# A change to a kernel

A Trainium2 kernel in raw Bass. Each change is traced through the code before it is run; then its result is given, and at the end why.

## The inputs

The reference program's inputs, by name, type and shape:

~~~text
r_dense_features: float32 [2048, 128]
ids: int32 [2048, 26]
tbl_0: float32 [12500, 128]
tbl_1: float32 [12500, 128]
tbl_2: float32 [1250, 128]
tbl_3: float32 [125000, 128]
tbl_4: float32 [12500, 128]
tbl_5: float32 [12500, 128]
tbl_6: float32 [1250, 128]
tbl_7: float32 [12500, 128]
tbl_8: float32 [1000, 128]
tbl_9: float32 [1000, 128]
tbl_10: float32 [1000, 128]
tbl_11: float32 [1000, 128]
tbl_12: float32 [12500, 128]
tbl_13: float32 [1250, 128]
tbl_14: float32 [12500, 128]
tbl_15: float32 [1000, 128]
tbl_16: float32 [1000, 128]
tbl_17: float32 [1000, 128]
tbl_18: float32 [1000, 128]
tbl_19: float32 [1000, 128]
tbl_20: float32 [12500, 128]
tbl_21: float32 [12500, 128]
tbl_22: float32 [1250, 128]
tbl_23: float32 [1000, 128]
tbl_24: float32 [1000, 128]
tbl_25: float32 [1000, 128]
W_top1: float32 [607, 512]
b_top1: float32 [512]
W_top2: float32 [512, 256]
b_top2: float32 [256]
W_top3: float32 [256, 1]
~~~

## The kernel

This version passes the check below.

~~~python
import numpy as np
import concourse.bass as bass
from concourse import mybir
from contextlib import ExitStack
P = 128
D = 128
TABLES = 26
FEATURES = TABLES + 1
LOOKED = [8, 9, 10, 11, 15, 16, 17, 18, 19, 23]
GATHERED = [k for k in range(TABLES) if k not in LOOKED]
ORDER = [0] + [1 + k for k in LOOKED] + [1 + k for k in GATHERED]
LOOKS = len(LOOKED)
LOOK_PAIRS = LOOKS // 2
ID_SLOTS = 5
AHEAD = 6
FIRST_GATHERED = 1 + LOOKS
PARTS = 8
UNIT_OF = 4
UNITS = len(GATHERED) // UNIT_OF
N = 256
TILES = N // P
TURNS = TILES * UNITS
ROW = 32
QUADS = P // ROW
IN_QUAD = N // QUADS
STEPS = 4
IN_STEP = IN_QUAD // STEPS
BLOCK = P // QUADS
RAWS = 3
SPREAD = 112
SHIFTS = (FEATURES - 1) // 2
CHUNK_I = 9
CHUNKS = FEATURES // CHUNK_I
CHUNK_ROWS = CHUNK_I * SHIFTS
WIDTH = FEATURES + SHIFTS
BANK = 512
H1 = 512
H2 = 256
L1 = H1 // P
L2 = H2 // P
def build(nc, dense_t, index_t, look_rows_t, tables, w1_dense, w1_pairs, b1, w2, b2, w3, y):
    fp32, fp32r, int32, int16 = mybir.dt.float32, mybir.dt.float32r, mybir.dt.int32, mybir.dt.int16
    ALU = mybir.AluOpType
    ACT = mybir.ActivationFunctionType
    batch = dense_t.shape[1]
    groups = batch // N
    table_rows = tables[LOOKED[0]].shape[0] // PARTS
    assert batch % N == 0 and all(tables[k].shape[0] == table_rows * PARTS for k in LOOKED)
    assert SPREAD < table_rows <= P and LOOKS % 2 == 0 and len(GATHERED) % UNIT_OF == 0 and FEATURES <= ROW
    assert TURNS == 8 and STEPS == 4 and LOOKS == 10 and AHEAD == 6 and groups > 3
    ctx = ExitStack()
    with ctx:
        def sbuf(name, shape, dt=fp32):
            return ctx.enter_context(nc.sbuf_tensor(name, shape, dt))
        def psum(name, shape):
            return ctx.enter_context(nc.psum_tensor(name, shape, fp32))
        def sem(name):
            return ctx.enter_context(nc.semaphore(name))
        table_high = sbuf("table_high", [P, LOOKS, PARTS, D], fp32r)
        table_low = sbuf("table_low", [P, LOOKS, PARTS, D], fp32r)
        match = [sbuf(f"match{b}", [P, PARTS, N], fp32r) for b in range(2)]
        look_ids = [sbuf(f"look_ids{b}", [P, 2, N], int16) for b in range(ID_SLOTS)]
        row_number = sbuf("row_number", [P, PARTS], int32)
        turned = [sbuf(f"turned{b}", [D, N * FEATURES + ROW - FEATURES]) for b in range(2)]
        rows = [sbuf(f"rows{b}", [P, len(GATHERED), D]) for b in range(2)]
        index = sbuf("index", [P, groups * TILES, len(GATHERED)], int32)
        grams = sbuf("grams", [P, FEATURES, IN_QUAD])
        pairs = sbuf("pairs", [P, 2, CHUNKS, N])
        hidden1 = sbuf("hidden1", [P, L1, N])
        hidden2 = sbuf("hidden2", [P, L2, N])
        dense = sbuf("dense", [D, batch])
        w1_dense_sum = sbuf("w1_dense_sum", [D, H1])
        w1_pairs_sb = sbuf("w1_pairs_sb", [P, CHUNKS, H1])
        w2_sb = sbuf("w2_sb", [P, L1, H2])
        w3_sb = sbuf("w3_sb", [P, L2])
        b1_sb = sbuf("b1_sb", [P, L1])
        b2_sb = sbuf("b2_sb", [P, L2])
        identity = sbuf("identity", [P, P])
        y_row = sbuf("y_row", [1, 2, N])
        raw = [place.rearrange("p a b -> p (a b)")[0:table_rows, 0:PARTS * D]
               for place in (grams[:], pairs[:].rearrange("p h c n -> p (h c) n"), hidden1[:])]
        w1_dense_second = hidden2[:].rearrange("p a b -> p (a b)")
        by_sample = [turned[b][:, 0:N * FEATURES].rearrange("d (n f) -> d n f", f=FEATURES) for b in range(2)]
        scratch = nc.dram_tensor("scratch", (QUADS, ROW, WIDTH, IN_QUAD), fp32).ap()
        look_ps = [psum(f"look_ps{b}", [P, 2, N]) for b in range(2)]
        mid_ps = [psum(f"mid_ps{b}", [P, BANK]) for b in range(3)]
        layer_ps = [psum(f"layer_ps{b}", [P, 2, N]) for b in range(2)]
        row_number_ps = psum("row_number_ps", [P, PARTS])
        first_index_in = sem("first_index_in")
        index_in = sem("index_in")
        look_ids_in = [sem(f"look_ids_in{b}") for b in range(ID_SLOTS)]
        raw_in = [sem(f"raw_in{b}") for b in range(RAWS)]
        dense_in = sem("dense_in")
        dense_rest_in = sem("dense_rest_in")
        w1_dense_in = sem("w1_dense_in")
        weights_in = sem("weights_in")
        gathered = [[sem(f"gathered{b}_{u}") for u in range(UNITS)] for b in range(2)]
        zeroed = sem("zeroed")
        identity_made = sem("identity_made")
        row_numbers_made = sem("row_numbers_made")
        row_numbers_copied = sem("row_numbers_copied")
        pads_zeroed = sem("pads_zeroed")
        tables_high = sem("tables_high")
        tables_split = sem("tables_split")
        weights_summed = sem("weights_summed")
        match_ready = sem("match_ready")
        look_done = sem("look_done")
        looked = sem("looked")
        dense_put = sem("dense_put")
        turn_done = sem("turn_done")
        gram_done = sem("gram_done")
        mid_out = sem("mid_out")
        scratch_in = sem("scratch_in")
        pairs_in = sem("pairs_in")
        last_chunk_in = sem("last_chunk_in")
        layer1_done = sem("layer1_done")
        hidden1_ready = sem("hidden1_ready")
        layer2_done = sem("layer2_done")
        hidden2_ready = sem("hidden2_ready")
        layer3_done = sem("layer3_done")
        y_copied = sem("y_copied")
        y_stored = [sem(f"y_stored{b}") for b in range(2)]
        SCRATCH_DMAS = 2 * 16
        PAIRS_DMAS = CHUNKS * QUADS * 16
        WEIGHT_DMAS = 5 * 16
        def after(eng, sem, count):
            if count > 0:
                eng.wait_ge(sem, count)
        def look_number(g, r):
            if g == 0:
                return 2 * r if r < AHEAD else AHEAD + r
            if g == 1 and r < AHEAD:
                return 2 * r + 1
            return LOOKS * g + r
        def pair_number(g, q):
            if g == 0:
                return 2 * q if q < AHEAD // 2 else AHEAD // 2 + q
            if g == 1 and q < AHEAD // 2:
                return 2 * q + 1
            return LOOK_PAIRS * g + q
        def pair_end(number):
            if number < AHEAD:
                return look_number(number % 2, number // 2 * 2 + 1) + 1
            return 2 * number + 2
        PERIOD = TURNS + STEPS
        def turn_number(g, k):
            if g == 0:
                return k
            first = TURNS + PERIOD * (g - 1)
            if k >= STEPS and g + 1 == groups:
                return first + (10, 11, 12, 13)[k - STEPS]
            return first + (2 * k + 1 if k < STEPS else k + STEPS)
        def gram_number(g, k):
            first = TURNS + PERIOD * g
            if g + 1 == groups:
                return first - PERIOD + (8, 9, 14, 15)[k]
            return first + 2 * k
        block = ctx.enter_context(nc.Block())
        def load_pairs(eng, g, c, signal):
            for s in range(QUADS):
                first = s * ROW * WIDTH + c * CHUNK_I * (WIDTH + 1) + 1
                skewed = bass.AP(scratch.tensor, first * IN_QUAD,
                                 [[(WIDTH + 1) * IN_QUAD, CHUNK_I], [IN_QUAD, SHIFTS], [1, IN_QUAD]])
                eng.dma_start(pairs[0:CHUNK_ROWS, g % 2, c, s * IN_QUAD:(s + 1) * IN_QUAD], skewed).then_inc(signal, 16)
        @block.sync
        def _(sp):
            def load_look_ids(g, q):
                number = pair_number(g, q)
                b = number % ID_SLOTS
                if number >= ID_SLOTS:
                    sp.wait_ge(match_ready, pair_end(number - ID_SLOTS))
                sp.dma_start(look_ids[b][:].rearrange("p r n -> p (r n)"),
                             look_rows_t[number:number + 1, :].broadcast_to([P, 2 * N])).then_inc(look_ids_in[b], 16)
            def load_raw(r):
                b = r % RAWS
                rows_of = tables[LOOKED[r]].rearrange("(p c) d -> p (c d)", c=PARTS)
                after(sp, tables_split, r - RAWS + 1)
                sp.dma_start(raw[b][0:SPREAD], rows_of[0:SPREAD]).then_inc(raw_in[b], 16)
                sp.dma_start(raw[b][SPREAD:table_rows], rows_of[SPREAD:table_rows]).then_inc(raw_in[b], 16)
            def repack(g):
                sp.wait_ge(mid_out, gram_number(g, STEPS - 1) + 1)
                after(sp, pairs_in, PAIRS_DMAS * g)
                flat = scratch.rearrange("s i j x -> (s i) j x")
                sp.dma_start(flat[:, 0:FEATURES], grams[:]).then_inc(scratch_in, 16)
                sp.dma_start(flat[:, FEATURES:WIDTH], grams[:, 0:SHIFTS]).then_inc(scratch_in, 16)
                sp.wait_ge(scratch_in, SCRATCH_DMAS * (g + 1))
                after(sp, layer1_done, 2 * (g - 1))
                for c in range(CHUNKS if g + 1 < groups else CHUNKS - 1):
                    load_pairs(sp, g, c, pairs_in)
            def store_y(g):
                sp.wait_ge(y_copied, g + 1)
                sp.dma_start(y[:, g * N:(g + 1) * N], y_row[:, g % 2, :]).then_inc(y_stored[g % 2], 16)
            load_raw(0)
            load_look_ids(0, 0)
            load_look_ids(1, 0)
            load_raw(1)
            load_raw(2)
            load_look_ids(0, 1)
            load_look_ids(1, 1)
            load_look_ids(0, 2)
            load_raw(3)
            load_raw(4)
            load_look_ids(1, 2)
            load_look_ids(0, 3)
            load_raw(5)
            load_raw(6)
            load_look_ids(0, 4)
            load_raw(7)
            load_look_ids(1, 3)
            load_raw(8)
            load_look_ids(1, 4)
            load_raw(9)
            sp.dma_start(dense[:, 0:N], dense_t[:, 0:N]).then_inc(dense_in, 16)
            sp.wait_ge(gram_done, 1)
            load_look_ids(2, 0)
            sp.dma_start(dense[:, N:], dense_t[:, N:]).then_inc(dense_rest_in, 16)
            load_look_ids(2, 1)
            sp.dma_start(w1_dense_sum[:], w1_dense[:, 0, :]).then_inc(w1_dense_in, 16)
            sp.dma_start(w1_dense_second, w1_dense[:, 1, :]).then_inc(w1_dense_in, 16)
            load_look_ids(2, 2)
            sp.dma_start(w1_pairs_sb[0:CHUNK_ROWS], w1_pairs).then_inc(weights_in, 16)
            sp.dma_start(b1_sb[:], b1).then_inc(weights_in, 16)
            sp.dma_start(w2_sb[:], w2).then_inc(weights_in, 16)
            sp.dma_start(b2_sb[:], b2).then_inc(weights_in, 16)
            sp.dma_start(w3_sb[:], w3).then_inc(weights_in, 16)
            for g in range(1, groups):
                if g + 1 < groups:
                    load_look_ids(g + 1, 3)
                repack(g - 1)
                if g + 1 < groups:
                    load_look_ids(g + 1, 4)
                if g >= 2 and g + 1 < groups:
                    store_y(g - 2)
                if g + 2 < groups:
                    for q in range(AHEAD // 2):
                        load_look_ids(g + 2, q)
            repack(groups - 1)
            store_y(groups - 3)
            store_y(groups - 2)
            store_y(groups - 1)
            for b in range(2):
                sp.wait_ge(y_stored[b], 16 * (groups // 2))
        @block.gpsimd
        def _(pool):
            nc.gpsimd.iota(row_number[:], pattern=[[1, PARTS]], base=0,
                           channel_multiplier=PARTS).then_inc(row_numbers_made, 1)
            nc.gpsimd.memset(identity[:], 0.0).then_inc(zeroed, 1)
            pool.wait_ge(zeroed, 1)
            nc.gpsimd.affine_select(out=identity[:], in_=identity[:], compare_op=ALU.not_equal, fill=1.0,
                                    base=0, pattern=[[-1, P]], channel_multiplier=1).then_inc(identity_made, 1)
            pool.wait_ge(first_index_in, 16)
            for j in range(groups * TILES):
                if j == 1:
                    pool.wait_ge(index_in, 16)
                for u in range(UNITS):
                    after(pool, turn_done, UNITS * (j - 2) + u + 1)
                    for n in range(UNIT_OF):
                        at = u * UNIT_OF + n
                        pool.indirect_dma_start(
                            out=rows[j % 2][:, at, :], out_offset=None, in_=tables[GATHERED[at]],
                            in_offset=bass.IndirectOffsetOnAxis(ap=index[:, j, at:at + 1], axis=0),
                        ).then_inc(gathered[j % 2][u], 16)
            pool.wait_ge(scratch_in, SCRATCH_DMAS * groups)
            pool.wait_ge(layer1_done, 2 * (groups - 2))
            load_pairs(pool, groups - 1, CHUNKS - 1, last_chunk_in)
        @block.tensor
        def _(pe):
            def look(g, r):
                number, pair = look_number(g, r), pair_number(g, r // 2)
                if g == 0:
                    pe.wait_ge(tables_split, r + 1)
                after(pe, looked, pair - 1)
                pe.wait_ge(match_ready, number + 1)
                for c in range(PARTS):
                    for part in (table_high, table_low):
                        last = nc.tensor.matmul(look_ps[pair % 2][:, r % 2, :], part[0:table_rows, r, c, :],
                                                match[number % 2][0:table_rows, c, :],
                                                start=(c == 0 and part is table_high),
                                                stop=(c == PARTS - 1 and part is table_low))
                last.then_inc(look_done, 1)
            def turn(g, k):
                j, u = g * TILES + k // UNITS, k % UNITS
                number = turn_number(g, k)
                after(pe, mid_out, number - 2)
                pe.wait_ge(gathered[j % 2][u], 16 * UNIT_OF * (j // 2 + 1))
                for n in range(UNIT_OF):
                    last = nc.tensor.transpose(mid_ps[number % 3][:, n * P:(n + 1) * P],
                                               rows[j % 2][:, u * UNIT_OF + n, :], identity[:])
                last.then_inc(turn_done, 1)
            def gram(g, k):
                number = gram_number(g, k)
                if k == 0:
                    pe.wait_ge(mid_out, turn_number(g, TURNS - 1 if g + 1 < groups else UNITS - 1) + 1)
                    pe.wait_ge(looked, pair_number(g, LOOK_PAIRS - 1) + 1)
                    pe.wait_ge(dense_put, g + 1)
                if k == STEPS // TILES and g + 1 == groups:
                    pe.wait_ge(mid_out, turn_number(g, TURNS - 1) + 1)
                after(pe, mid_out, number - 2)
                for i in range(IN_STEP):
                    for s in range(QUADS):
                        x = k * IN_STEP + i
                        n = (x // BLOCK * P + s * BLOCK + x % BLOCK) * FEATURES
                        last = nc.tensor.matmul(
                            mid_ps[number % 3][s * ROW:(s + 1) * ROW, i * FEATURES:(i + 1) * FEATURES],
                            turned[g % 2][:, n:n + ROW], turned[g % 2][:, n:n + FEATURES], start=True, stop=True)
                last.then_inc(gram_done, 1)
            def layer1(g, o):
                if o == 0 and g + 1 < groups:
                    pe.wait_ge(pairs_in, PAIRS_DMAS * (g + 1))
                if o == 0 and g + 1 == groups:
                    pe.wait_ge(pairs_in, PAIRS_DMAS * (g + 1) - QUADS * 16)
                    pe.wait_ge(last_chunk_in, QUADS * 16)
                if o == 2:
                    after(pe, y_copied, g)
                nc.tensor.matmul(layer_ps[o // 2][:, o % 2, :], w1_dense_sum[:, o * P:(o + 1) * P],
                                 dense[:, g * N:(g + 1) * N], start=True, stop=False)
                for c in range(CHUNKS):
                    last = nc.tensor.matmul(layer_ps[o // 2][:, o % 2, :], w1_pairs_sb[0:CHUNK_ROWS, c, o * P:(o + 1) * P],
                                            pairs[0:CHUNK_ROWS, g % 2, c, :], start=False, stop=(c == CHUNKS - 1))
                if o % 2 == 1:
                    last.then_inc(layer1_done, 1)
            def layer2(g):
                pe.wait_ge(hidden1_ready, L1 * (g + 1))
                for o in range(L2):
                    for c in range(L1):
                        last = nc.tensor.matmul(layer_ps[0][:, o, :], w2_sb[:, c, o * P:(o + 1) * P], hidden1[:, c, :],
                                                start=(c == 0), stop=(c == L1 - 1))
                last.then_inc(layer2_done, 1)
            def layer3(g):
                pe.wait_ge(hidden2_ready, L2 * (g + 1))
                for c in range(L2):
                    last = nc.tensor.matmul(layer_ps[1][0:1, 0, :], w3_sb[:, c:c + 1], hidden2[:, c, :],
                                            start=(c == 0), stop=(c == L2 - 1))
                last.then_inc(layer3_done, 1)
            pe.wait_ge(identity_made, 1)
            pe.wait_ge(pads_zeroed, 2)
            for r in range(AHEAD):
                look(0, r)
                look(1, r)
                if r > 0:
                    turn(0, r - 1)
            look(0, 6)
            turn(0, 5)
            look(0, 7)
            turn(0, 6)
            look(0, 8)
            turn(0, 7)
            look(0, 9)
            pe.wait_ge(dense_in, 16)
            for g in range(1, groups - 1):
                if g == 2:
                    pe.wait_ge(dense_rest_in, 16)
                    pe.wait_ge(weights_summed, 1)
                    pe.wait_ge(weights_in, WEIGHT_DMAS)
                gram(g - 1, 0)
                turn(g, 0)
                look(g, 6)
                if g >= 2:
                    layer1(g - 2, 0)
                    layer1(g - 2, 1)
                gram(g - 1, 1)
                turn(g, 1)
                look(g, 7)
                if g >= 2:
                    layer1(g - 2, 2)
                    layer1(g - 2, 3)
                gram(g - 1, 2)
                turn(g, 2)
                look(g, 8)
                if g >= 2:
                    layer2(g - 2)
                gram(g - 1, 3)
                turn(g, 3)
                look(g, 9)
                if g >= 2:
                    layer3(g - 2)
                turn(g, 4)
                look(g + 1, 0)
                look(g + 1, 1)
                turn(g, 5)
                look(g + 1, 2)
                turn(g, 6)
                look(g + 1, 3)
                turn(g, 7)
                look(g + 1, 4)
                look(g + 1, 5)
            g = groups - 1
            for k in range(STEPS):
                gram(g - 1, k)
                turn(g, k)
                look(g, AHEAD + k)
            layer1(g - 2, 0)
            layer1(g - 2, 1)
            gram(g, 0)
            layer1(g - 2, 2)
            gram(g, 1)
            turn(g, 4)
            turn(g, 5)
            turn(g, 6)
            turn(g, 7)
            layer1(g - 2, 3)
            gram(g, 2)
            layer2(g - 2)
            gram(g, 3)
            layer3(g - 2)
            for g in (groups - 2, groups - 1):
                for o in range(L1):
                    layer1(g, o)
                layer2(g)
                layer3(g)
        @block.vector
        def _(dve):
            def matches(g, r):
                number, pair = look_number(g, r), pair_number(g, r // 2)
                b = pair % ID_SLOTS
                if r % 2 == 0:
                    dve.wait_ge(look_ids_in[b], 16 * (pair // ID_SLOTS + 1))
                after(dve, look_done, number - 1)
                shape = [table_rows, PARTS, N]
                nc.vector.tensor_tensor(
                    match[number % 2][0:table_rows],
                    look_ids[b][0:table_rows, r % 2].unsqueeze(1).broadcast_to(shape),
                    row_number_ps[0:table_rows].unsqueeze(2).broadcast_to(shape),
                    ALU.is_equal).then_inc(match_ready, 1)
            def split_low(r):
                dve.wait_ge(tables_high, r + 1)
                nc.vector.tensor_tensor(table_low[0:table_rows, r].rearrange("p c d -> p (c d)"), raw[r % RAWS],
                                        table_high[0:table_rows, r].bitcast(fp32).rearrange("p c d -> p (c d)"),
                                        ALU.subtract).then_inc(tables_split, 1)
            dve.wait_ge(row_numbers_made, 1)
            nc.vector.tensor_copy(row_number_ps[:], row_number[:]).then_inc(row_numbers_copied, 1)
            for b in range(2):
                nc.vector.memset(turned[b][:, N * FEATURES:], 0.0).then_inc(pads_zeroed, 1)
            dve.wait_ge(row_numbers_copied, 1)
            for r in range(LOOKS):
                matches(0, r)
                split_low(r)
                if r < AHEAD:
                    matches(1, r)
            for r in range(AHEAD, LOOKS):
                matches(1, r)
            dve.wait_ge(w1_dense_in, 2 * 16)
            nc.vector.tensor_tensor(w1_dense_sum[:], w1_dense_sum[:], w1_dense_second, ALU.add).then_inc(weights_summed, 1)
            for g in range(2, groups):
                for r in range(LOOKS):
                    matches(g, r)
        @block.scalar
        def _(act):
            def split_high(r):
                act.wait_ge(raw_in[r % RAWS], 2 * 16 * (r // RAWS + 1))
                nc.scalar.copy(table_high[0:table_rows, r].rearrange("p c d -> p (c d)"),
                               raw[r % RAWS]).then_inc(tables_high, 1)
            def take_look(g, pair):
                number = pair_number(g, pair)
                act.wait_ge(look_done, pair_end(number))
                nc.scalar.copy(by_sample[g % 2][:, :, 1 + 2 * pair:3 + 2 * pair],
                               look_ps[number % 2][:].rearrange("d f n -> d n f")).then_inc(looked, 1)
            def take_turned(g, k):
                tile, u = k // UNITS, k % UNITS
                act.wait_ge(turn_done, TURNS * g + k + 1)
                first = FIRST_GATHERED + u * UNIT_OF
                nc.scalar.copy(by_sample[g % 2][:, tile * P:(tile + 1) * P, first:first + UNIT_OF],
                               mid_ps[turn_number(g, k) % 3][:].rearrange("d (f x) -> d x f", f=UNIT_OF)).then_inc(mid_out, 1)
            def put_dense(g):
                nc.scalar.copy(by_sample[g % 2][:, :, 0].rearrange("d (t s x) -> d s t x", t=TILES, s=QUADS),
                               dense[:, g * N:(g + 1) * N].rearrange("d (s t x) -> d s t x", t=TILES, s=QUADS)).then_inc(
                                   dense_put, 1)
            def take_gram(g, k):
                act.wait_ge(gram_done, STEPS * g + k + 1)
                if k == 0:
                    after(act, scratch_in, SCRATCH_DMAS * g)
                nc.scalar.copy(grams[:, :, k * IN_STEP:(k + 1) * IN_STEP],
                               mid_ps[gram_number(g, k) % 3][:, 0:IN_STEP * FEATURES].rearrange(
                                   "p (x j) -> p j x", j=FEATURES)).then_inc(mid_out, 1)
            def relu1(g, half):
                act.wait_ge(layer1_done, 2 * g + half + 1)
                for o in (2 * half, 2 * half + 1):
                    nc.scalar.activation(hidden1[:, o, :], layer_ps[half][:, o % 2, :], ACT.Relu,
                                         bias=b1_sb[:, o:o + 1]).then_inc(hidden1_ready, 1)
            def relu2(g):
                act.wait_ge(layer2_done, g + 1)
                for o in range(L2):
                    nc.scalar.activation(hidden2[:, o, :], layer_ps[0][:, o, :], ACT.Relu,
                                         bias=b2_sb[:, o:o + 1]).then_inc(hidden2_ready, 1)
            def copy_y(g):
                act.wait_ge(layer3_done, g + 1)
                after(act, y_stored[g % 2], 16 * (g // 2))
                nc.scalar.copy(y_row[:, g % 2, :], layer_ps[1][0:1, 0, :]).then_inc(y_copied, 1)
            nc.scalar.dma_start(index[:, 0], index_t[:, 0:len(GATHERED)]).then_inc(first_index_in, 16)
            nc.scalar.dma_start(index[:, 1:].rearrange("p a b -> p (a b)"),
                                index_t[:, len(GATHERED):]).then_inc(index_in, 16)
            for r in range(RAWS):
                split_high(r)
            for r in range(AHEAD):
                if r % 2 == 1:
                    take_look(0, r // 2)
                    take_look(1, r // 2)
                split_high(r + RAWS)
                if r > 0:
                    take_turned(0, r - 1)
            split_high(9)
            take_turned(0, 5)
            take_look(0, 3)
            take_turned(0, 6)
            take_turned(0, 7)
            take_look(0, 4)
            act.wait_ge(dense_in, 16)
            put_dense(0)
            act.wait_ge(tables_split, LOOKS)
            for g in range(1, groups - 1):
                if g == 2:
                    act.wait_ge(weights_summed, 1)
                    act.wait_ge(weights_in, WEIGHT_DMAS)
                take_gram(g - 1, 0)
                take_turned(g, 0)
                if g >= 2:
                    relu1(g - 2, 0)
                take_gram(g - 1, 1)
                take_turned(g, 1)
                take_look(g, 3)
                if g >= 2:
                    relu1(g - 2, 1)
                take_gram(g - 1, 2)
                take_turned(g, 2)
                if g >= 2:
                    relu2(g - 2)
                take_gram(g - 1, 3)
                take_turned(g, 3)
                take_look(g, 4)
                if g >= 2:
                    copy_y(g - 2)
                take_turned(g, 4)
                take_look(g + 1, 0)
                take_turned(g, 5)
                if g == 1:
                    act.wait_ge(dense_rest_in, 16)
                put_dense(g)
                take_turned(g, 6)
                take_look(g + 1, 1)
                take_turned(g, 7)
                take_look(g + 1, 2)
            g = groups - 1
            take_gram(g - 1, 0)
            take_turned(g, 0)
            take_gram(g - 1, 1)
            take_turned(g, 1)
            take_look(g, 3)
            take_gram(g - 1, 2)
            take_turned(g, 2)
            put_dense(g)
            take_gram(g - 1, 3)
            take_turned(g, 3)
            take_look(g, 4)
            relu1(g - 2, 0)
            take_gram(g, 0)
            take_gram(g, 1)
            take_turned(g, 4)
            take_turned(g, 5)
            take_turned(g, 6)
            take_turned(g, 7)
            relu1(g - 2, 1)
            take_gram(g, 2)
            relu2(g - 2)
            take_gram(g, 3)
            copy_y(g - 2)
            for g in (groups - 2, groups - 1):
                for half in range(2):
                    relu1(g, half)
                relu2(g)
                copy_y(g)
def kernel(**inputs):
    import concourse.bacc as bacc
    from concourse.bass_utils import run_bass_kernel_spmd
    a = {name: np.ascontiguousarray(value) for name, value in inputs.items()}
    w1, w2, w3 = a["W_top1"], a["W_top2"], a["W_top3"]
    batch = a["ids"].shape[0]
    groups = batch // N
    n_pairs = FEATURES * (FEATURES - 1) // 2
    w1_dense = np.stack([w1[:D], w1[D + n_pairs:]], axis=1)
    row_of = {}
    for i in range(FEATURES):
        for j in range(i + 1, FEATURES):
            row_of[i, j] = D + len(row_of)
    order = []
    for i in range(FEATURES):
        for s in range(1, SHIFTS + 1):
            one, two = ORDER[i], ORDER[(i + s) % FEATURES]
            order.append(row_of[min(one, two), max(one, two)])
    w1_pairs = w1[order].reshape(CHUNKS, CHUNK_ROWS, H1).transpose(1, 0, 2)
    index = a["ids"][:, GATHERED].reshape(batch // P, P, len(GATHERED)).transpose(1, 0, 2).reshape(P, -1)
    low_halves = np.ascontiguousarray(a["ids"]).view(np.int16).reshape(batch, TABLES, -1)[:, :, 0]
    look_rows = low_halves[:, LOOKED].reshape(groups, N, LOOK_PAIRS, 2).transpose(0, 2, 3, 1)
    opening = look_rows[0:2, 0:AHEAD // 2].transpose(1, 0, 2, 3).reshape(-1, 2 * N)
    look_rows = np.concatenate([opening, look_rows[0, AHEAD // 2:].reshape(-1, 2 * N),
                                look_rows[1, AHEAD // 2:].reshape(-1, 2 * N), look_rows[2:].reshape(-1, 2 * N)])
    dense_t = a["r_dense_features"].reshape(groups, TILES, QUADS, BLOCK, D).transpose(4, 0, 2, 1, 3).reshape(D, batch)
    arrays = {
        "dense_t": dense_t, "index": index, "look_rows": look_rows,
        **{f"table{k}": a[f"tbl_{k}"] for k in range(TABLES)},
        "w1_dense": w1_dense, "w1_pairs": w1_pairs, "b1": a["b_top1"].reshape(L1, P).T,
        "w2": w2.reshape(L1, P, H2).transpose(1, 0, 2), "b2": a["b_top2"].reshape(L2, P).T,
        "w3": w3.reshape(L2, P).T,
    }
    arrays = {name: np.ascontiguousarray(v) for name, v in arrays.items()}
    nc = bacc.Bacc("TRN2", target_bir_lowering=False, num_devices=1, dynamic_dma_scratch_size=4096)
    ap = {name: nc.dram_tensor(f"in_{name}", v.shape, mybir.dt.from_np(v.dtype), kind="ExternalInput").ap()
          for name, v in arrays.items()}
    y = nc.dram_tensor("out_y", (1, batch), mybir.dt.float32, kind="ExternalOutput").ap()
    build(nc, ap["dense_t"], ap["index"], ap["look_rows"], [ap[f"table{k}"] for k in range(TABLES)],
          ap["w1_dense"], ap["w1_pairs"], ap["b1"], ap["w2"], ap["b2"], ap["w3"], y)
    result = run_bass_kernel_spmd(nc, [{f"in_{name}": v for name, v in arrays.items()}], core_ids=[0])
    out = result.results[0]["out_y"].reshape(groups, QUADS, TILES, BLOCK)
    return np.ascontiguousarray(out.transpose(0, 2, 1, 3)).reshape(batch, 1)
~~~

## The check

Each version is built for the chip and then run in the instruction-level simulator with its race detector on. The run must end, and the outputs must be finite and agree with the reference within bounds. A version can fail by a data race, a semaphore race, a deadlock, NaN or inf, wrong values, a read of memory that it has not written, or a refusal by the build. The simulator fills memory that was never written with NaN and refuses most reads of bytes that still belong to an earlier tile. The race detector takes semaphore waits and drains, with what follows from them, as order. Queue order serves between TensorE's matmuls and transposes, except in the row-tile case below; on another engine it does not order a compute instruction's write after an earlier compute instruction's read, whatever the distance. It also counts as data races, when nothing orders them, two engines on one PSUM bank and 32-partition quadrant, reads included; two matmuls from different row tiles of one tiling mode into one bank and quadrant; and two Pool instructions in which different Q7 cores both read or both write the same 16 partitions, the cores being counted from each operand's start partition. A wait on an engine's compute instruction covers its earlier compute instructions. Most reads of SBUF or PSUM bytes last written under another tensor's name are refused, padding included.

## Change 1, to the kernel above

~~~diff
--- before.py
+++ after.py
@@ -84,7 +84,9 @@
         scratch = nc.dram_tensor("scratch", (QUADS, ROW, WIDTH, IN_QUAD), fp32).ap()
         look_ps = [psum(f"look_ps{b}", [P, 2, N]) for b in range(2)]
         mid_ps = [psum(f"mid_ps{b}", [P, BANK]) for b in range(3)]
-        layer_ps = [psum(f"layer_ps{b}", [P, 2, N]) for b in range(2)]
+        layer_banks = psum("layer_banks", [P, 2, 2, N])
+        layer_ps = [layer_banks[:, b] for b in range(2)]
+        raw_ps = layer_banks[:].rearrange("p b h n -> p (b h n)")[0:table_rows]
         row_number_ps = psum("row_number_ps", [P, PARTS])
         first_index_in = sem("first_index_in")
         index_in = sem("index_in")
@@ -101,6 +103,7 @@
         row_numbers_copied = sem("row_numbers_copied")
         pads_zeroed = sem("pads_zeroed")
         tables_high = sem("tables_high")
+        raw_copied = sem("raw_copied")
         tables_split = sem("tables_split")
         weights_summed = sem("weights_summed")
         match_ready = sem("match_ready")
@@ -424,7 +427,8 @@
                     ALU.is_equal).then_inc(match_ready, 1)
             def split_low(r):
                 dve.wait_ge(tables_high, r + 1)
-                nc.vector.tensor_tensor(table_low[0:table_rows, r].rearrange("p c d -> p (c d)"), raw[r % RAWS],
+                dve.wait_ge(raw_copied, r + 1)
+                nc.vector.tensor_tensor(table_low[0:table_rows, r].rearrange("p c d -> p (c d)"), raw_ps,
                                         table_high[0:table_rows, r].bitcast(fp32).rearrange("p c d -> p (c d)"),
                                         ALU.subtract).then_inc(tables_split, 1)
             dve.wait_ge(row_numbers_made, 1)
@@ -450,6 +454,9 @@
                 act.wait_ge(raw_in[r % RAWS], 2 * 16 * (r // RAWS + 1))
                 nc.scalar.copy(table_high[0:table_rows, r].rearrange("p c d -> p (c d)"),
                                raw[r % RAWS]).then_inc(tables_high, 1)
+            def copy_raw(r):
+                after(act, tables_split, r)
+                nc.scalar.copy(raw_ps, raw[r % RAWS]).then_inc(raw_copied, 1)
             def take_look(g, pair):
                 number = pair_number(g, pair)
                 act.wait_ge(look_done, pair_end(number))
@@ -491,17 +498,23 @@
                                 index_t[:, len(GATHERED):]).then_inc(index_in, 16)
             for r in range(RAWS):
                 split_high(r)
+                if r == 0:
+                    copy_raw(0)
             for r in range(AHEAD):
+                copy_raw(r + 1)
                 if r % 2 == 1:
                     take_look(0, r // 2)
                     take_look(1, r // 2)
                 split_high(r + RAWS)
                 if r > 0:
                     take_turned(0, r - 1)
+            copy_raw(7)
             split_high(9)
             take_turned(0, 5)
+            copy_raw(8)
             take_look(0, 3)
             take_turned(0, 6)
+            copy_raw(9)
             take_turned(0, 7)
             take_look(0, 4)
             act.wait_ge(dense_in, 16)
~~~

### Trace

1. The diff by hunk.
 - PSUM: `layer_ps` changes from two tensors to two views of one `layer_banks` [P, 2, 2, 256] fp32. `raw_ps` is a flat [table_rows, 1024] view of the same tensor.
 - New semaphore `raw_copied`.
 - `split_low(r)` gains a wait on `raw_copied` and reads `raw_ps` in place of `raw[r % RAWS]`.
 - New `copy_raw(r)` on ScalarE: waits `tables_split` >= r, copies `raw[r % RAWS]` into `raw_ps`.
 - The ScalarE opening gets `copy_raw(0)` after `split_high(0)`, `copy_raw(r + 1)` at the head of each AHEAD trip, then 7, 8 and 9 among the later takes.

2. Space and shape. `look_ps` takes two banks, `mid_ps` three, `layer_banks` 2·2·256·4 = 4096 bytes, so two, and `row_number_ps` one: eight, as before. The offset of `layer_banks` is 10 KiB, bank aligned. Each `layer_ps[b]` is then exactly one bank, and a matmul into `layer_ps[o // 2][:, o % 2, :]` covers 1 KiB inside it. `raw_ps` has PARTS·D = 1024 columns, the width of `raw[b]` and of `table_low[...,r]` flattened. Shapes agree.

3. Operand legality. `copy_raw` writes fp32 to PSUM from ScalarE, a 4-byte dtype. The Trainium skill (PSUM) allows this, and allows VectorE at most one tensor input from PSUM, a second being read as zeros. `split_low` has `raw_ps` in PSUM and `table_high` in SBUF: one. The copy and the subtract span two banks; the skill limits a matmul output to one bank and mentions multi-bank reads in one instruction on trn2, but does not say anything special of a ScalarE write over two. Contiguous banks in one partition are ordinary addresses. Values: fp32 copied to fp32, so the subtraction sees the same numbers.

4. Does `copy_raw(r)` read loaded bytes? It has no `raw_in` wait of its own. `split_high(r)` holds that wait and precedes it on the same queue each time: `split_high(0)` before `copy_raw(0)`; 1 and 2 before the loop; in trip 0 `split_high(3)`, used by `copy_raw(3)` in trip 2; trip 3 issues `split_high(6)`, used in trip 5; trip 5 issues `split_high(8)` before `copy_raw(8)`; `split_high(9)` precedes `copy_raw(9)`. The wait blocks the in-order queue, so the DMA has landed.

5. Can `load_raw(r + 3)` overwrite `raw` under `copy_raw(r)`? It does `after(sp, tables_split, r - RAWS + 1)`, which for r + 3 means `tables_split` >= r + 1, so `split_low(r)` is done. That waited `raw_copied` >= r + 1, so the copy's read is over. The first case, `load_raw(3)`, needs 1; the last, `load_raw(9)`, needs 7. Both also cover `split_high` through `tables_high`.

6. `raw_ps` is one slot. Write r after read r-1: `copy_raw(r)` waits `tables_split` >= r, so subtract r-1 has finished; the ScalarE write and VectorE read of the two banks never overlap. Read r after write r: `raw_copied` >= r + 1. Increments come from one engine in order. Before `copy_raw(0)` nobody touches these banks.

7. Handover of the banks to TensorE. The first writer is `layer1(0, 0)` at g = 2. `look(0, 9)` earlier on that queue waited `tables_split` >= 10, which follows `split_low(9)`, which followed `copy_raw(9)`. Its `start=True` overwrites whatever `copy_raw` left, and the bytes are under the same name `layer_banks`.

8. Reuse of grams, pairs and hidden1, now read last by ScalarE too. ScalarE's own order does not cover a write after a read, but `act.wait_ge(tables_split, LOOKS)` before `take_gram(0, 0)` covers subtract 9 and thus all ten copies. Pairs are loaded only after `mid_out` of those grams; `hidden1` is written later still by `relu1`.

9. Is there a cycle? ScalarE now stops on subtracts inside its opening. VectorE runs M0, S0, M1, M2, S1, M3, M4, S2, M5, ..., with match n waiting `look_done` >= n - 1.
 - `copy_raw(1)`: S0 needs `split_high(0)` and `copy_raw(0)`, both issued. Passes.
 - Trip 1: `copy_raw(2)` needs S1, behind M2 (`look_done` >= 1), and look(0, 0) needs only S0. `take_look(0, 0)` needs 3 looks: look(0, 1) has S1 and M2. `take_look(1, 0)` needs 4: M3 stands before S2, so it is not held by a later copy.
 - Trip 2: `copy_raw(3)` needs S2, behind M4 (3 looks); copy 2 is done. `split_high(5)` needs `load_raw(5)`, after S2 and after ids waiting for M2 and M3.

10. Middle and last trips.
 - Trip 3: `copy_raw(4)` needs S3 behind M6, needing 5 looks; look(0, 2) needs S2, M4 and `looked` >= 1. Takes need 7 and 8 looks: S3, M6, M7 suffice.
 - Trip 4: `copy_raw(5)` needs S4 behind M8 (7 looks). Turn (0, 3) follows looks 8 and 9, wanting `looked` 3 and 4, both given in trip 3.
 - Trip 5: `copy_raw(6)` needs S5 behind M10 (9 looks). Takes need 11 and 12; look(0, 5) wants S5. `split_high(8)` wants `load_raw(8)` after S5.
 - `copy_raw(7)`: S6 behind M12, 11 looks; `load_raw(9)` wants 7 subtracts, met. Turn (0, 5) follows look(0, 6), needing S6 and `looked` >= 5; 6 exist.
 - `copy_raw(8)`: S7 behind M13, 12 looks, with copy 7 done. `take_look(0, 3)` wants 14 looks: look(0, 7) needs S7. Turn 6 follows it.
 - `copy_raw(9)`: S8 behind M14, 13 looks. Turn 7 follows look(0, 8), S8, `looked` >= 6. `take_look(0, 4)` wants 16 looks: S9 has copy 9. The chain always advances.

11. Forecast. No fault stands. The riskiest access is the single `raw_ps` slot shared by ScalarE and VectorE, closed by `after(act, tables_split, r)` and `dve.wait_ge(raw_copied, r + 1)`; the placement of the copies leaves no cycle. Residual doubt lies in the two-bank PSUM tensor and its write. The version should pass.

Verdict before the run: it passes the check (chance of passing: 90 in 100).

### Result

The version passed the check.

## Why change 1 passed

A near version deadlocked:

~~~text
DeadlockException: Deadlock detected!
simulate(): machine quiescent with 10 timeline(s) still parked — deadlock:
  Core 0: DVE is stuck at I-5408 (TensorTensor, kernel.py:431): raw_copied (Sem128) is 8 and must be >= 9. Everything found on this core that adds to it has run; ACT I-5634 (TensorCopy, kernel.py:459) is the last in program order.
  Core 0: PE is stuck at I-1460 (EventSemaphore, just before kernel.py:279): tables_split (Sem129) is 8 and must be >= 9. DVE I-5408 (TensorTensor, kernel.py:431) would add 1, but DVE is stuck at it; 1 more instruction would add to it.
[cut]
~~~

From that version to this one:

~~~diff
--- before.py
+++ after.py
@@ -502,8 +502,8 @@
                     copy_raw(0)
             for r in range(AHEAD):
+                copy_raw(r + 1)
                 if r % 2 == 1:
                     take_look(0, r // 2)
                     take_look(1, r // 2)
-                copy_raw(r + 1)
                 split_high(r + RAWS)
                 if r > 0:
@@ -512,6 +512,8 @@
             split_high(9)
             take_turned(0, 5)
+            copy_raw(8)
             take_look(0, 3)
             take_turned(0, 6)
+            copy_raw(9)
             take_turned(0, 7)
             take_look(0, 4)
~~~

The place most easily broken is the single slot `raw_ps`. `split_low(r)` now waits for `raw_copied` >= r + 1, while `copy_raw(r)` waits for `tables_split` >= r. All ten copies must therefore be issued, each where ScalarE has not yet blocked on something that needs it. The printed lines issue `copy_raw(0)`, six from the loop (1 to 6), then 7, 8 and 9: ten increments for ten subtracts.

The near version shows what the last two prevent. Its `raw_copied` stood at 8, exactly copies 0 to 7, and the message says everything found that adds to it had run. `split_low(8)`, which needs 9, waited for ever; `look(0, 8)` then waited for `tables_split` >= 9. The lines `copy_raw(8)` and `copy_raw(9)` supply the missing increments. The moved loop copy did not cause that hang, since copies 1 to 6 had run.

Placement holds too: `copy_raw(8)` stands before `take_look(0, 3)` and `copy_raw(9)` before `take_turned(0, 7)`, whose turn follows `look(0, 8)`. Copy 9 waits only for subtract 8, which copy 8 releases.

Before the banks pass to `layer1`, TensorE's `pe.wait_ge(tables_split, r + 1)` in `look(0, 9)` covers all ten copies and subtracts. The deciding rule, that a wait needs enough issued increments, comes from the code and the message.

The trace in hindsight. The forecast was right. Steps 9 and 10 decided it: they follow each copy to the subtract it waits for and reach "S9 has copy 9", one of the two pairings that the near version lacked; it hung at the other, subtract 8 and copy 8. Step 6 closes the reuse of the one slot and step 7 the handover to TensorE. The doubt left in step 11 about the two-bank tensor and its ScalarE write is settled for the build and the simulator only; a run on a chip is not run.

To carry over. When a change puts a staging copy with its own semaphore between a producer and a consumer, count the issued copies against the consumer's highest wait, then check that each copy stands on its queue before any wait that depends on it.
